# A change to a kernel

A Trainium2 kernel in Tile. Each change is traced through the code before it is run; then its result is given, and at the end why.

## The inputs

The reference program's inputs, by name, type and shape:

~~~text
x: float32 [16, 1024, 256]
adj: int32 [1024, 1024]
L0_gnn_W: float32 [256, 256]
L0_gnn_a: float32 [128]
L1_gnn_W: float32 [256, 256]
L1_gnn_a: float32 [512, 1]
L2_gnn_W: float32 [256, 256]
L2_gnn_a: float32 [4, 128]
L3_gnn_W: float32 [256, 256]
L3_gnn_a: float32 [512, 1]
~~~

## The kernel

This version passes the check below.

~~~python
import math
from contextlib import ExitStack
import concourse.bass as bass
import concourse.tile as tile
from concourse import mybir
from concourse._compat import with_exitstack
from concourse.masks import make_identity
F32 = mybir.dt.float32
BF16 = mybir.dt.bfloat16
I32 = mybir.dt.int32
U8 = mybir.dt.uint8
U16 = mybir.dt.uint16
AF = mybir.ActivationFunctionType
ALU = mybir.AluOpType
AX = mybir.AxisListType
PSUM = bass.MemoryType.PSUM
P = 128
EPS = 1e-5
SHIFT = 60.0
STREAMS = 4
WBUFS = 18
HBUFS = 6
FOUR = (-8, -8, -5, 0, 1, 0, 3, 5, 5, 5, 5, 1, 4, 5, 5, 5, 5, 6, 8, 8, 10)
SHORT = (-4, -4, -4, 0, 1, 0, 3, 5, 5, 5, 5, 1, 4, 5, 5, 5, 5, 6, 8, 8, 10)
NEXT = (-4, -4, -4, 1, 3, 2, 5, 8, 8, 8, 8, 4, 7, 8, 8, 8, 8, 9, 10, 10, 12)
ONE = (2, 2, 2, 3, 4, 3, 5, 7, 7, 7, 7, 4, 7, 8, 8, 8, 8, 8, 11, 11, 12)
SOON = (0, 0, 0, 1, 2, 1, 3, 4, 4, 5, 5, 2, 5, 6, 6, 7, 7, 7, 8, 8, 10)
FIRST = (-4, -4, -4, -2, -0.9, -1, -1, -0.8, -0.8, -0.8, -0.8, 0, 0, 1, 1, 1, 1, 1, 2, 2, 4)
TIGHT = (4, 4, 4, 5, 6, 5, 7, 8, 8, 8, 8, 6, 8, 9, 9, 9, 9, 9, 10, 10, 12)
LAST = (0, 0, 0, 1, 3, 2.8, 2.8, 4, 4, 4, 4, 4, 4, 4, 4, 4, 4, 4, 5, 5, 5)
LATE = (0, 0, 0, 1, 2, 1, 3, 4, 4, 4, 4, 2, 4, 5, 5, 5, 5, 5, 6, 6, 8)
LAYERS = [
    (4, 0.2, 0, 0),
    (1, 0.2, 0, 0),
    (4, 0.2, 128, 1),
    (1, 0.01, 0, 1),
]
@with_exitstack
def kernel_body(ctx: ExitStack, tc: tile.TileContext, x, adj, ws, avs, out):
    nc = tc.nc
    B, N, F = x.shape
    C = N // P
    K = F // P
    HALF = C // 2
    const = ctx.enter_context(tc.tile_pool(name="const", bufs=1))
    ident = const.tile([P, P], F32, name="ident")
    make_identity(nc, ident)
    neghalf = const.tile([P, C], F32, name="neghalf")
    nc.gpsimd.memset(neghalf, -0.5)
    half1 = const.tile([P, 1], F32, name="half1")
    nc.gpsimd.memset(half1, 0.5)
    ones = const.tile([P, P], F32, name="ones")
    nc.gpsimd.memset(ones, 1.0)
    identb = const.tile([P, P], BF16, name="identb")
    masks = [const.tile([P, C, N], U8, name=f"mask{i}") for i in range(2)]
    wx = []
    for l, (H, _, _, _) in enumerate(LAYERS):
        wx.append(const.tile([P, K, F + 2 * H], F32, name=f"wx{l}"))
    nbias = [const.tile([P, 1], F32, name=f"nbias{l}") for l in range(len(LAYERS))]
    rbias = [const.tile([P, 1], F32, name=f"rbias{l}") for l in range(len(LAYERS))]
    cbias = [const.tile([P, 1], F32, name=f"cbias{l}") for l in range(len(LAYERS))]
    shift60 = const.tile([P, 1], F32, name="shift60")
    nc.gpsimd.memset(shift60, SHIFT)
    warm = const.tile([P, 1], F32, name="warm")
    xpool = ctx.enter_context(tc.tile_pool(name="xpool", bufs=STREAMS))
    prep = ctx.enter_context(tc.tile_pool(name="prep", bufs=2))
    small = ctx.enter_context(tc.tile_pool(name="small", bufs=4))
    work = ctx.enter_context(tc.tile_pool(name="work", bufs=2))
    ps_g = ctx.enter_context(tc.tile_pool(name="ps_g", bufs=2, space=PSUM))
    ps = ctx.enter_context(tc.tile_pool(name="ps", bufs=4, space=PSUM))
    dram = ctx.enter_context(tc.tile_pool(name="dram", bufs=4, space=bass.MemoryType.DRAM))
    L = len(LAYERS)
    steps = order_of_steps(B, L)
    xs = {}
    state = [dict() for _ in steps]
    def bank(*shape):
        t = ps.tile([P, 512], F32, name="bank")
        n = math.prod(shape)
        if len(shape) == 1:
            return t[:, 0:n]
        names = "abc"[:len(shape)]
        return t[:, 0:n].rearrange(f"p ({' '.join(names)}) -> p {' '.join(names)}",
                                   **dict(zip(names, shape)))
    def heads_of(t, H):
        return t[..., 0:F + H].rearrange("p c (h d) -> p c h d", h=H)
    def load_weights(l, queue=nc.sync):
        H = LAYERS[l][0]
        for k in range(K):
            queue.dma_start(out=heads_of(wx[l], H)[:, k, :, 0:F // H],
                            in_=ws[l][k * P:(k + 1) * P, :].rearrange("p (h d) -> p h d", h=H))
    def weight_columns(l):
        H, slope, hs, _ = LAYERS[l]
        D = F // H
        st = {}
        def vectors(queue=nc.sync):
            st["a"] = work.tile([P, HALF, H, D], F32, name="w", bufs=WBUFS)
            queue.dma_start(
                out=st["a"][0:1, 2:4],
                in_=bass.AP(tensor=avs[l].tensor, offset=avs[l].offset,
                            ap=[[0, 1], [D, 2], [hs, H], [1, D]]))
        def spread():
            pa = bank(2, H, D)
            nc.tensor.matmul(pa.rearrange("p t h d -> p (t h d)"), lhsT=ones[0:1, :],
                             rhs=st["a"][0:1, 2:4].rearrange("p t h d -> p (t h d)"),
                             start=True, stop=True)
            nc.scalar.activation(st["a"][:, 0:2], pa, AF.Copy)
        def columns(ks=range(K)):
            for k in ks:
                for part in range(2):
                    prod = st["a"][:, 2 + part]
                    wk = heads_of(wx[l], H)[:, k]
                    nc.vector.tensor_mul(prod, wk[:, :, 0:D], st["a"][:, part])
                    nc.vector.tensor_reduce(
                        wk[:, :, D] if part else wx[l][:, k, F + H:F + 2 * H], prod, AX.X, ALU.add)
            if K - 1 not in ks:
                return
            st["sq"] = small.tile([P, K, H], F32, name="sq", bufs=1)
            wd = heads_of(wx[l], H)[:, :, :, D]
            nc.vector.tensor_tensor(st["sq"], wd, wd, op=ALU.mult)
        def bound():
            pn = bank(H)
            for k in range(K):
                nc.tensor.matmul(pn, lhsT=ones, rhs=st["sq"][:, k, :], start=(k == 0),
                                 stop=(k == K - 1))
            top = small.tile([P, 1], F32, name="top", bufs=1)
            nc.vector.tensor_reduce(top, pn, AX.X, ALU.max)
            nc.gpsimd.tensor_tensor(top, top, half1, op=ALU.pow)
            nc.gpsimd.tensor_scalar(cbias[l], top, 16.01, None, op0=ALU.mult)
            nc.gpsimd.tensor_scalar(nbias[l], top, -16.01 * slope, None, op0=ALU.mult)
            nc.gpsimd.tensor_scalar(rbias[l], top, -16.01 * (1.0 - slope), SHIFT,
                                    op0=ALU.mult, op1=ALU.add)
        def vectors_down():
            a = st["a"] = const.tile([P, K, 2 * H], F32, name=f"down{l}")
            if H > 1:
                nc.gpsimd.memset(a, 0.0)
            for part, column in ((1, 0), (0, H)):
                for h in range(H):
                    for k in range(K):
                        if h * D // P <= k <= ((h + 1) * D - 1) // P:
                            lo = max(h * D, k * P)
                            size = min((h + 1) * D, (k + 1) * P) - lo
                            nc.sync.dma_start(
                                out=a[lo - k * P:lo - k * P + size, k, column + h:column + h + 1],
                                in_=bass.AP(tensor=avs[l].tensor,
                                            offset=avs[l].offset + h * hs + part * D + lo - h * D,
                                            ap=[[1, size], [1, 1]]))
        def turned():
            pt = bank(K, K, P)
            for k in range(K):
                wk = heads_of(wx[l], H)[:, k, :, 0:D]
                size = min(D, P)
                for lo in range(0, F, size):
                    h, d = divmod(lo, D)
                    nc.tensor.matmul(pt[lo % P:lo % P + size, lo // P, k, :],
                                     lhsT=wk[:, h, d:d + size], rhs=ident, start=True, stop=True)
            st["wT"] = work.tile([P, K, K, P], F32, name="w", bufs=WBUFS)
            nc.scalar.activation(st["wT"], pt, AF.Copy)
        def products():
            pw = bank(K, 2 * H)
            for k in range(K):
                for d in range(K):
                    nc.tensor.matmul(pw[:, k, :], lhsT=st["wT"][:, d, k, :], rhs=st["a"][:, d, :],
                                     start=(d == 0), stop=(d == K - 1))
            wd = heads_of(wx[l], H)[:, :, :, D]
            nc.scalar.activation(wd, pw[:, :, 0:H], AF.Copy)
            nc.scalar.activation(wx[l][:, :, F + H:F + 2 * H], pw[:, :, H:2 * H], AF.Copy)
            st["sq"] = small.tile([P, K, H], F32, name="sq", bufs=1)
            nc.gpsimd.tensor_tensor(st["sq"], wd, wd, op=ALU.mult)
        if l > 0:
            return vectors_down, turned, products, bound
        return vectors, spread, columns, bound
    pairs = {}
    def mask_rows(c):
        st = {}
        def fetch_rows():
            st["raw"] = work.tile([P, N], I32, name="w", bufs=WBUFS)
            nc.sync.dma_start(out=st["raw"], in_=adj.rearrange("(p c) j -> p c j", p=P)[:, c])
        def sign():
            st["sgn"] = work.tile([P, 2, N], BF16, name="w", bufs=WBUFS)
            nc.vector.tensor_scalar(st["sgn"][:, 0], st["raw"], -1.0, 1.0, op0=ALU.max,
                                    op1=ALU.min)
        def turn():
            if c < HALF:
                if c % 2 == 0:
                    pairs[c // 2] = ps_g.tile([P, 2, C, P], BF16, name="g")
                pm = pairs[c // 2][:, c % 2]
            else:
                pm = ps.tile([P, C, P], BF16, name="bank")
            st["pm"] = pm
            sgn = st["sgn"][:, 0].rearrange("p (q c) -> p c q", c=C)
            for jc in range(C):
                nc.tensor.transpose(pm[:, jc, :], sgn[:, jc, :], identb)
        def positive():
            nc.vector.tensor_scalar(masks[0][:, :, c * P:(c + 1) * P], st["pm"], 0.0, None,
                                    op0=ALU.is_gt)
        def nonzero():
            nc.scalar.activation(masks[1][:, :, c * P:(c + 1) * P], st["pm"], AF.Square)
        return fetch_rows, sign, turn, positive, nonzero
    def load(b, parts=1):
        xs[b] = xpool.tile([P, C, F], F32, name="x")
        xb = x[b].rearrange("(p c) f -> p c f", p=P)
        for i in range(parts):
            q = slice(i * C // parts, (i + 1) * C // parts)
            nc.sync.dma_start(out=xs[b][:, q], in_=xb[:, q])
    def preparation(n):
        b, l = steps[n]
        H, slope, _, _ = LAYERS[l]
        D = F // H
        st = state[n]
        def stats(half):
            if half == 0:
                st["bn"] = small.tile([P, C, 6], F32, name="bn")
            bn = st["bn"]
            for c in range(half * HALF, (half + 1) * HALF):
                nc.vector.bn_stats(bn[:, c, :], xs[b][:, c, :])
            q = slice(half * HALF, (half + 1) * HALF)
            if n == len(steps) - 1:
                combine(q, nc.vector)
            elif n == 0:
                if half == 1:
                    combine_end(slice(0, HALF), nc.vector)
                combine(q, nc.vector)
            elif H == 1:
                combine(q, nc.gpsimd)
                combine_end(q, nc.gpsimd)
        def combine_all():
            if n == 0:
                combine_end(slice(HALF, C), nc.vector)
            elif H > 1:
                combine(slice(0, C), nc.gpsimd)
                combine_end(slice(0, C), nc.gpsimd)
        def combine(q, engine):
            bn = st["bn"]
            m0, s0, m1, s1 = (bn[:, q, i] for i in (1, 2, 4, 5))
            if q.start == 0:
                st["rstd"] = small.tile([P, C], F32, name="rstd")
                st["shift"] = small.tile([P, C], F32, name="shift")
                st["dev"] = small.tile([P, C], F32, name="dev")
            rstd, shift, dev = (st[i][:, q] for i in ("rstd", "shift", "dev"))
            engine.tensor_tensor(dev, m0, m1, op=ALU.subtract)
            engine.tensor_tensor(dev, dev, dev, op=ALU.mult)
            engine.tensor_scalar(dev, dev, 0.25, EPS, op0=ALU.mult, op1=ALU.add)
            engine.tensor_tensor(rstd, s0, s1, op=ALU.add)
            engine.tensor_scalar(rstd, rstd, 1.0 / F, None, op0=ALU.mult)
            engine.tensor_tensor(rstd, rstd, dev, op=ALU.add)
            nc.gpsimd.tensor_tensor(rstd, rstd, neghalf[:, q], op=ALU.pow)
            engine.tensor_tensor(shift, m0, m1, op=ALU.add)
        def combine_end(q, engine):
            rstd, shift = (st[i][:, q] for i in ("rstd", "shift"))
            engine.tensor_tensor(shift, shift, rstd, op=ALU.mult)
            engine.tensor_scalar(shift, shift, -0.5, None, op0=ALU.mult)
        def normalise(half):
            xn = st["xn", half] = prep.tile([P, K, HALF, P], F32, name="rows", bufs=HBUFS)
            for q in range(HALF):
                c = half * HALF + q
                nc.scalar.activation(xn[:, :, q, :],
                                     xs[b][:, c, :].rearrange("p (k i) -> p k i", k=K), AF.Relu,
                                     bias=st["shift"][:, c:c + 1], scale=st["rstd"][:, c:c + 1])
        def split(half):
            xn = st["xn", half].rearrange("p k q i -> p (k q i)").bitcast(U16)
            bits = prep.tile([P, 2, K * HALF * P], U16, name="rows", bufs=HBUFS)
            nc.scalar.activation(bits, xn.rearrange("p (n s) -> p s n", s=2), AF.Copy)
            st["turned", half] = prep.tile([P, 2, K * HALF, P], U16, name="rows", bufs=HBUFS)
            nc.sync.dma_start_transpose(
                out=st["turned", half].rearrange("p s n i -> p (s n) i"),
                in_=bits.rearrange("p s n -> p (s n)"))
        def merge(half):
            st["hT", half] = prep.tile([P, K, HALF * P], F32, name="rows", bufs=HBUFS)
            nc.scalar.activation(
                st["hT", half].rearrange("p k i -> p (k i)").bitcast(U16).rearrange(
                    "p (n s) -> p n s", s=2),
                st["turned", half].rearrange("p s n i -> p (n i) s"), AF.Copy)
        def transpose(half, k):
            if 1 < n < len(steps) - 1:
                (merge if k else split)(half)
                return
            if k == 0:
                st["hT", half] = prep.tile([P, K, HALF * P], F32, name="rows", bufs=HBUFS)
            pt = bank(HALF, P)
            for q in range(HALF):
                nc.tensor.transpose(pt[:, q, :], st["xn", half][:, k, q, :], ident)
            nc.scalar.activation(st["hT", half][:, k, :], pt.rearrange("p q i -> p (q i)"),
                                 AF.Copy)
        def project(c):
            if c == 0:
                st["whx"] = prep.tile([P, C, F + 2 * H], F32, name="whx", bufs=3)
                st["rcol"] = small.tile([P, C, H], F32, name="rcol")
            half, q = divmod(c, HALF)
            pw = bank(F + 2 * H)
            for k in range(K):
                nc.tensor.matmul(pw, lhsT=st["hT", half][:, k, q * P:(q + 1) * P],
                                 rhs=wx[l][:, k, :], start=(k == 0), stop=(k == K - 1))
            nc.scalar.activation(st["whx"][:, c, :], pw, AF.Copy)
            if q < HALF - 1:
                return
            s = slice(half * HALF, (half + 1) * HALF)
            wh = heads_of(st["whx"], H)[:, s]
            nc.scalar.activation(st["rcol"][:, s], wh[:, :, :, D], AF.Exp, bias=rbias[l],
                                 scale=1.0 - slope)
            nc.scalar.activation(wh[:, :, :, D], wh[:, :, :, D], AF.Exp, bias=nbias[l],
                                 scale=slope)
            nc.gpsimd.tensor_tensor(wh[:, :, :, 0:D], wh[:, :, :, 0:D],
                                    wh[:, :, :, D:D + 1].to_broadcast([P, HALF, H, D]),
                                    op=ALU.mult)
        def factors():
            gcol = st["gcol"] = small.tile([P, C, H], F32, name="gcol")
            nc.scalar.activation(gcol, st["whx"][:, :, F + H:F + 2 * H], AF.Relu, bias=cbias[l])
            nc.scalar.activation(gcol, gcol, AF.Exp, bias=shift60, scale=-(1.0 - slope))
        def rows():
            if n == len(steps) - 1:
                return
            pt = bank(P)[0:C * H]
            nc.tensor.transpose(pt, st["gcol"].rearrange("p c h -> p (c h)"), ident)
            gT = small.tile([C * H, P], F32, name="gT", bufs=2)
            nc.scalar.activation(gT, pt, AF.Copy)
            st["grow"] = dram.tile([H, C, P], F32, name="grow")
            nc.sync.dma_start(out=st["grow"].rearrange("h c i -> c h i"), in_=gT)
        out = [lambda: stats(0), lambda: stats(1), combine_all, lambda: normalise(0), lambda: normalise(1)]
        for half in range(2):
            out += [lambda half=half, k=k: transpose(half, k) for k in range(K)]
            out += [lambda c=c: project(c) for c in range(half * HALF, (half + 1) * HALF)]
        out += [factors, rows, lambda: fetch_heads(n + 1), lambda: None]
        if n == len(steps) - 1:
            st["stats"], st["combined"] = stats, lambda half: combine_end(
                slice(half * HALF, (half + 1) * HALF), nc.vector)
            out[0:3] = [lambda: None] * 3
        return [(at, piece) for at, piece in zip(agenda_of[n], out, strict=True)]
    def direct(n, h):
        return h == 0 and n in (0, len(steps) - 1)
    def fetch(n, h):
        if direct(n, h):
            return
        gs = state[n]["gs", h] = work.tile([P, N], F32, name="gs", bufs=2)
        nc.sync.dma_start(out=gs, in_=state[n]["grow"][h].rearrange("c i -> (c i)")
                          .partition_broadcast(P))
    def broadcast(n, h):
        g = state[n]["g", h] = ps_g.tile([P, N], F32, name="g")
        if direct(n, h):
            for c in range(C):
                nc.tensor.transpose(g[:, c * P:(c + 1) * P],
                                    state[n]["gcol"][:, c, h:h + 1].to_broadcast([P, P]), ident)
            return
        nc.scalar.activation(g, state[n]["gs", h], AF.Copy)
    def weights(n, h, jc):
        parts = 2 if n == len(steps) - 1 else 1
        if parts > 1 and jc:
            return
        js = range(C) if parts > 1 else (jc,)
        for j in js:
            state[n]["w", h, j] = work.tile([P, N], F32, name="w", bufs=WBUFS)
        for i in range(parts):
            s = slice(i * N // parts, (i + 1) * N // parts)
            for j in js:
                nc.vector.scalar_tensor_tensor(
                    state[n]["w", h, j][:, s], state[n]["g", h][:, s],
                    state[n]["rcol"][:, j, h:h + 1],
                    masks[LAYERS[steps[n][1]][3]][:, j, s], op0=ALU.max, op1=ALU.mult)
    def aggregate(n, h, i0, per):
        H = LAYERS[steps[n][1]][0]
        D = F // H
        st = state[n]
        if h == 0 and i0 == 0:
            st["y"] = work.tile([P, C, H, D + 1], F32, name="y")
        acc = bank(per, D + 1)
        cols = P // 2 if H > 1 else P
        for q in range(per):
            for jc in range(C):
                for o in range((i0 + q) * P, (i0 + q + 1) * P, cols):
                    nc.tensor.matmul(acc[o % P:o % P + cols, q, :],
                                     lhsT=st["w", h, jc][:, o:o + cols],
                                     rhs=st["whx"][:, jc, h * (D + 1):(h + 1) * (D + 1)], start=(jc == 0),
                                     stop=(jc == C - 1))
        if n == len(steps) - 1:
            b = steps[n][0]
            y = st["y"][:, i0, 0, 0:D]
            r = small.tile([P, 1], F32, name="rlast")
            nc.vector.reciprocal(r, acc[:, 0, D:D + 1])
            nc.vector.tensor_scalar(y, acc[:, 0, 0:D], r, 0.0, op0=ALU.mult, op1=ALU.max)
            nc.vector.tensor_add(xs[b][:, i0, :], xs[b][:, i0, :], y)
            nc.sync.dma_start(out=out[b].rearrange("(p c) f -> p c f", p=P)[:, i0],
                              in_=xs[b][:, i0, :])
            return
        nc.scalar.activation(st["y"][:, i0:i0 + per, h, :], acc, AF.Copy)
    def slack(n):
        return LAYERS[steps[n + 1][1]][0] == 1
    def finish(n):
        b, l = steps[n]
        H = LAYERS[l][0]
        D = F // H
        st = state[n]
        def views(half):
            s = slice(half * HALF, (half + 1) * HALF)
            return (xs[b][:, s, :].rearrange("p c (h d) -> p (c h) d", h=H),
                    st["y"][:, s, :, 0:D].rearrange("p c h d -> p (c h) d"),
                    st["r"][:, s, :].rearrange("p c h -> p (c h)"))
        def divide():
            st["r"] = small.tile([P, C, H], F32, name="r")
            nc.vector.reciprocal(st["r"], st["y"][:, :, :, D])
        def scaled(half):
            xh, yh, r = views(half)
            rb = r[:, :, None].to_broadcast([P, HALF * H, D])
            if l < L - 1:
                e = st["e", half] = prep.tile([P, HALF * H, D], F32, name="rows",
                                                    bufs=HBUFS)
                if H > 1 and slack(n):
                    nc.vector.scalar_tensor_tensor(e, yh, 0.0, rb, op0=ALU.min, op1=ALU.mult)
            nc.gpsimd.tensor_tensor(yh, yh, rb, op=ALU.mult)
            if l < L - 1 and not (H > 1 and slack(n)):
                nc.gpsimd.tensor_scalar(e, yh, 0.0, -3.0e38, op0=ALU.min, op1=ALU.max)
        def exponential(half):
            if l < L - 1:
                nc.scalar.activation(st["e", half], st["e", half], AF.Exp)
        def add(half):
            xh, yh, r = views(half)
            if l < L - 1:
                e = st["e", half]
                nc.vector.scalar_tensor_tensor(e, e, -1.0, yh, op0=ALU.add, op1=ALU.max)
                nc.gpsimd.tensor_add(xh, xh, e)
                return
            if n == len(steps) - 4:
                nc.gpsimd.tensor_scalar(yh, yh, 0.0, 3.0e38, op0=ALU.max, op1=ALU.min)
                nc.gpsimd.tensor_add(xh, xh, yh)
                return
            nc.vector.scalar_tensor_tensor(xh, yh, 0.0, xh, op0=ALU.max, op1=ALU.add)
        def store(half):
            nc.sync.dma_start(
                out=out[b].rearrange("(p c) f -> p c f", p=P)[:, half * HALF:(half + 1) * HALF],
                in_=xs[b][:, half * HALF:(half + 1) * HALF, :])
            if half == 1 and b + STREAMS < B:
                load(b + STREAMS)
        if n == len(steps) - 3:
            def early(half):
                xh, yh, r = views(half)
                rb = r[:, :, None].to_broadcast([P, HALF * H, D])
                e = st["e", half] = prep.tile([P, HALF * H, D], F32, name="rows", bufs=HBUFS)
                nc.vector.scalar_tensor_tensor(e, yh, 0.0, rb, op0=ALU.min, op1=ALU.mult)
                if half == 0:
                    exponential(half)
                nc.vector.tensor_tensor(yh, yh, rb, op=ALU.mult)
            def late(half):
                xh, yh, r = views(half)
                e = st["e", half]
                nc.vector.scalar_tensor_tensor(e, e, -1.0, yh, op0=ALU.add, op1=ALU.max)
                nc.vector.tensor_add(xh, xh, e)
            def begin():
                divide()
                early(0)
                late(0)
                state[-1]["stats"](0)
                early(1)
                state[-1]["combined"](0)
            def end():
                late(1)
                state[-1]["stats"](1)
                state[-1]["combined"](1)
            return [(-1, begin), (1, lambda: exponential(1)), (1, end)]
        at = (0, 0, 0, 0, 1, 1, 1) if slack(n) and H > 1 else (0, 0, 1, 1, 2, 2, 3)
        return list(zip(at, (divide, lambda: scaled(0), lambda: scaled(1), lambda: exponential(0),
                             lambda: exponential(1), lambda: add(0), lambda: add(1)))) + (
                    [(4, lambda: store(0)), (4, lambda: store(1))] if l == L - 1 else [])
    def groups(n):
        if LAYERS[steps[n][1]][0] == 1:
            return [(0, i, 1) for i in range(C)]
        return [(h, i, HALF) for h in range(LAYERS[steps[n][1]][0]) for i in (0, HALF)]
    tiles = [(n, h, jc) for n, (b, l) in enumerate(steps) for h in range(LAYERS[l][0])
             for jc in range(C)]
    place = {t: i for i, t in enumerate(tiles)}
    done = {"tiles": 0, "g": 0, "gs": 0, "rows": 0, "free": 0, "prepared": 0}
    agenda = []
    def prepare(upto):
        while agenda and agenda[0][0] <= upto:
            _, n, piece, last = agenda.pop(0)
            piece()
            if last:
                done["prepared"] = n + 1
    def plan(n):
        new = preparation(n)
        agenda.extend((at, n, piece, i == len(new) - 1) for i, (at, piece) in enumerate(new))
        agenda.sort(key=lambda a: a[:2])
    def fetch_heads(below=0):
        done["rows"] = max(done["rows"], below)
        while done["gs"] < min(done["g"] + 2 * C, len(tiles)):
            n, h, _ = tiles[done["gs"]]
            if n >= done["rows"]:
                break
            fetch(n, h)
            done["gs"] += C
    def emit_heads(i):
        while done["g"] <= min(i + C // 2, done["tiles"] + C, len(tiles) - 1):
            n, h, _ = tiles[done["g"]]
            if n >= done["prepared"]:
                break
            broadcast(n, h)
            done["g"] += C
            fetch_heads()
    def emit_tiles(upto, must=False):
        while done["tiles"] < min(upto, len(tiles)):
            i = done["tiles"]
            if i == done["g"] and tiles[i][0] >= done["prepared"] and must:
                prepare(max(a[0] for a in agenda if a[1] == tiles[i][0]))
            emit_heads(i)
            if i >= done["g"]:
                return
            weights(*tiles[i])
            done["tiles"] += 1
    last, agenda_of = {}, []
    for n, (b, l) in enumerate(steps):
        free = -99
        if b % STREAMS in last:
            over = last[b % STREAMS] + 1
            free = 8 * over + (8 if l == 0 else 2 if LAYERS[steps[over][1]][0] == 1 else 4)
        last[b % STREAMS] = n
        start = 8 * (n - 2)
        kind = ONE if LAYERS[l][0] == 1 else SOON if n < 3 else FOUR
        if kind is FOUR and free > start + kind[0]:
            kind = SHORT if slack(n - 2) else NEXT
        if kind is ONE and free > start + kind[0]:
            kind = TIGHT
        if free > start + kind[0]:
            kind = LATE
            start = max(free, agenda_of[-1][0] + 5, start - LATE[7])
        if n == len(steps) - 1:
            kind, start = LAST, 8 * (n - 1)
        agenda_of.append([start + k for k in kind] if n > 1 else FIRST)
        if n > 2:
            assert agenda_of[n][7] >= 8 * (n - 2)
            assert agenda_of[n][3] >= agenda_of[n - 1][12]
    ending = []
    later = {}
    with tc.manual_schedule():
        blocks = [mask_rows(c) for c in range(C)]
        layer = [weight_columns(l) for l in range(L)]
        layer[0][0](nc.scalar)
        load(0, 2)
        load_weights(0)
        for c in range(C):
            blocks[c][0]()
        load(1)
        load_weights(1)
        for i in range(2, STREAMS):
            load(i)
        for l in range(1, L):
            layer[l][0]()
        nc.scalar.activation(warm, half1, AF.Exp)
        nc.vector.tensor_copy(identb, ident)
        layer[0][1]()
        first = [piece for _, piece in preparation(0)]
        order = (
            [first[0], first[1], first[3], lambda: layer[0][2](range(1)), first[2],
             lambda: layer[0][2](range(1, K)), first[5], first[6], first[4], layer[0][3]]
            + [blocks[c][1] for c in range(4)]
            + [first[7], first[8], blocks[0][2], blocks[4][1], blocks[5][1], blocks[0][3],
               first[9], first[10], blocks[1][2], blocks[6][1], blocks[7][1], blocks[1][3],
               first[11], first[12], blocks[2][2], blocks[0][4],
               lambda: prepare(-4), first[13], first[14], blocks[1][4], blocks[2][3],
               blocks[3][2], first[15], first[16], blocks[3][3]]
            + [first[17], blocks[4][2], first[18], first[19], lambda: emit_heads(0),
               blocks[5][2], blocks[6][2], blocks[4][3], blocks[4][4], blocks[5][3], blocks[5][4],
               blocks[6][3], blocks[7][2], blocks[2][4], blocks[3][4], blocks[7][3],
               lambda: prepare(-2), blocks[6][4], lambda: prepare(-1), blocks[7][4]])
        plan(1)
        planned = 2
        done["prepared"] = 1
        for piece in order:
            piece()
        emit_tiles(C, must=True)
        prepare(-0.5)
        for i in range(2, STREAMS):
            load_weights(i)
        for l, at in ((1, 2), (2, 8 * 3 + 4), (3, 8 * 5 + 4)):
            for i, piece in zip((0, 1, 7), layer[l][1:]):
                later[at + i] = piece
        for n in range(len(steps)):
            for k, (h, i0, per) in enumerate(groups(n)):
                while planned < len(steps) and min(
                        a[0] for a in agenda_of[planned:planned + 2]) <= 8 * n + k:
                    plan(planned)
                    planned += 1
                while ending and ending[0][0] < k:
                    ending.pop(0)[1]()
                emit_tiles(place[n, h, C - 1] + 1, must=True)
                aggregate(n, h, i0, per)
                if i0 + per == C:
                    done["free"] = place[n, h, C - 1] + 1
                while ending and ending[0][0] <= k:
                    ending.pop(0)[1]()
                upto = min(done["tiles"] + (6 if per > 1 else 3), done["free"] + WBUFS)
                emit_heads(upto - 1 + (C // 2 if per == 1 and k >= C - 2 else 0))
                if 8 * n + k in later:
                    later[8 * n + k]()
                prepare(8 * n + k)
                emit_tiles(upto)
            for _, piece in ending:
                piece()
            ending = finish(n) if n < len(steps) - 1 else []
def order_of_steps(B, L):
    depth = B // STREAMS * L
    one = [[(k // L * STREAMS + s, k % L) for k in range(depth)] for s in range(STREAMS)]
    turns = [0, 1, 2, 0, 3, 1, 2] + [0, 3, 1, 0, 2, 1, 3, 2] * (depth // 2 - 1) + [3]
    return [one[s].pop(0) for s in turns]
_OUT = ((16, 1024, 256), "float32")
def kernel(**inputs):
    import numpy as np
    import concourse.bacc as bacc
    from concourse.bass_utils import run_bass_kernel_spmd
    nc = bacc.Bacc("TRN2", target_bir_lowering=False, num_devices=1)
    arrays, aps = {}, {}
    for name, a in inputs.items():
        a = np.ascontiguousarray(a)
        arrays[f"in_{name}"] = a
        aps[name] = nc.dram_tensor(f"in_{name}", a.shape, mybir.dt.from_np(a.dtype),
                                   kind="ExternalInput").ap()
    out = nc.dram_tensor("out_0", _OUT[0], mybir.dt.from_np(np.dtype(_OUT[1])),
                         kind="ExternalOutput").ap()
    with tile.TileContext(nc) as tc:
        kernel_body(tc, aps["x"], aps["adj"], [aps[f"L{l}_gnn_W"] for l in range(4)],
                         [aps[f"L{l}_gnn_a"] for l in range(4)], out)
    r = run_bass_kernel_spmd(nc, [arrays], core_ids=[0])
    return r.results[0]["out_0"]
~~~

## The check

Each version is built for the chip and then run in the instruction-level simulator with its race detector on. The run must end, and the outputs must be finite and agree with the reference within bounds. A version can fail by a data race, a semaphore race, a deadlock, NaN or inf, wrong values, a read of memory that it has not written, or a refusal by the build. The simulator fills memory that was never written with NaN and refuses most reads of bytes that still belong to an earlier tile. Tile gives a tile its slot at its first write; tiles of one tag take their slots in the order in which the code first writes them, while other ready work may be reordered; a deadlock over slots is found when the kernel is built. The race detector takes semaphore waits and drains, with what follows from them, as order. Queue order serves between TensorE's matmuls and transposes, except in the row-tile case below; on another engine it does not order a compute instruction's write after an earlier compute instruction's read, whatever the distance. It also counts as data races, when nothing orders them, two engines on one PSUM bank and 32-partition quadrant, reads included; two matmuls from different row tiles of one tiling mode into one bank and quadrant; and two Pool instructions in which different Q7 cores both read or both write the same 16 partitions, the cores being counted from each operand's start partition. A wait on an engine's compute instruction covers its earlier compute instructions. Most reads of SBUF or PSUM bytes last written under another tensor's name are refused, padding included.

## Change 1, to the kernel above

~~~diff
--- before.py
+++ after.py
@@ -27,6 +27,7 @@
 SOON = (0, 0, 0, 1, 2, 1, 3, 4, 4, 5, 5, 2, 5, 6, 6, 7, 7, 7, 8, 8, 10)
 FIRST = (-4, -4, -4, -2, -0.9, -1, -1, -0.8, -0.8, -0.8, -0.8, 0, 0, 1, 1, 1, 1, 1, 2, 2, 4)
 TIGHT = (4, 4, 4, 5, 6, 5, 7, 8, 8, 8, 8, 6, 8, 9, 9, 9, 9, 9, 10, 10, 12)
+FIFTH = (-13, -13, -13, -10, -9, -10, -8, -6, -6, -6, -6, -9, -8, -5, -5, -5, -5, -4, 8, 8, 10)
 LAST = (0, 0, 0, 1, 3, 2.8, 2.8, 4, 4, 4, 4, 4, 4, 4, 4, 4, 4, 4, 5, 5, 5)
 LATE = (0, 0, 0, 1, 2, 1, 3, 4, 4, 4, 4, 2, 4, 5, 5, 5, 5, 5, 6, 6, 8)
 LAYERS = [
@@ -519,10 +520,12 @@
         if free > start + kind[0]:
             kind = LATE
             start = max(free, agenda_of[-1][0] + 5, start - LATE[7])
+        if n == 4:
+            kind, start = FIFTH, 16
         if n == len(steps) - 1:
             kind, start = LAST, 8 * (n - 1)
         agenda_of.append([start + k for k in kind] if n > 1 else FIRST)
-        if n > 2:
+        if n > 4:
             assert agenda_of[n][7] >= 8 * (n - 2)
             assert agenda_of[n][3] >= agenda_of[n - 1][12]
     ending = []
@@ -573,7 +576,7 @@
         for n in range(len(steps)):
             for k, (h, i0, per) in enumerate(groups(n)):
                 while planned < len(steps) and min(
-                        a[0] for a in agenda_of[planned:planned + 2]) <= 8 * n + k:
+                        a[0] for a in agenda_of[planned:planned + 3]) <= 8 * n + k:
                     plan(planned)
                     planned += 1
                 while ending and ending[0][0] < k:
~~~

### Trace

1. Hunks in order.
 - `FIFTH` is a new agenda tuple with no storage of its own.
 - `if n == 4: kind, start = FIFTH, 16` moves preparation(4), touching tags `bn`, `rstd`, `shift`, `dev`, `rows` (6), `whx` (3), `rcol`, `gcol` (4 each) and PSUM `bank`.
 - The asserts now start at n=5.
 - The planning window widens from two entries to three.

2. Step order. `turns` begins 0,1,2,0,3,1,2,0, so the steps are 0:(0,0), 1:(1,0), 2:(2,0), 3:(0,1), 4:(3,0), 5:(1,1), 6:(2,1), 7:(0,2). Does step 4 depend on an earlier result? It is layer 0 of batch 3; x[3] comes from `for i in range(2, STREAMS): load(i)`, and wx[0] with its biases is built before the loop. The first to change xs[3] is finish(4). Early reading has its data.

3. Tuple length and internal order. FIFTH has 21 entries, and preparation returns 3+2+2·(2+4)+4 = 21, so `strict=True` holds. Times:
 - 3: both stats and combine_all.
 - 6: normalise(0), split(0).
 - 7: normalise(1) (index 4), split(1) (index 11).
 - 8: merge(0), merge(1).
 - 10: project 0-3; 11: project 4-7; 12: factors.
 - 24: rows and fetch; 26: last.
 
 The stable sort on `(at, n)` keeps index order at ties, so each producer precedes its consumer.

4. Is plan(4) called by time 3? At t=0 the window from 2 starts with 0, and plan(2) runs. At t=3 the window [3:6] holds first entries 12, 3, 26, so plan(3) runs; then [4:7] gives 3, so plan(4) runs. The old window [3:5] would also have found the 3. Remaining early plans only append timed closures. The window never empties while `planned < len(steps)`.

5. Asserts. n=5 is ONE from 24 (free is 20): agenda_of[5][7] = 31 ≥ 24, and [3] = 27 ≥ 8. Step 5 does not take LATE, so `agenda_of[-1][0] + 5` does not pick up FIFTH. The skipped n=3 and n=4 asserts guarded ordering, so the pools need tracing.

6. `whx`, 3 buffers. n=3 uses TIGHT from 8, with project(0) at 16; n=2 projects at 4. First writes are therefore steps 0,1,2,4,3,5,6,7. Could step 4 at t=10 wait on a later reader? Its slot is step 0's, whose last aggregate is t=7. Step 3 at 16 takes step 1's, last read at 15. Step 5 at 31 takes step 2's, finished at 23. Step 6 at 39 can take step 3's (done 31), and even step 4's is read for the last time by the aggregate at 39, emitted before `prepare(8 * n + k)`. No cycle.

7. `rows`, 6 buffers, taken by strict rotation as the worst case. Step 2 writes xn0, bits0, turned0 (1), xn1, bits1, turned1 (2), hT0 (3), hT1 (5). Step 4's three at t=6 follow turned0 (merged 3), xn1, bits1. At t=7 they follow turned1 (merged 5), hT0 (projected by 5), and hT1, whose last projects are at 7 but sort first as (7,2). finish(0) has no slack: e0 at 8 reuses xn0; hT0 and hT1 reuse bits0 and turned0, the latter read by merge(0) just before; e1 at 9 reuses xn1.

8. Next trips on `rows`. Step 3 at 13 and 14 reuses bits1, turned1, e0 (added 10), hT0 (10), hT1 (11), e1 (added 11). Its hT0 at 15, finish(1)'s e0 at 16, hT1 at 16 and e1 at 17 reuse xn0, bits0, turned0 (merged 15), xn1. Every release comes earlier in code.

9. Small tags. With 4 buffers, step 4 is the fourth user and step 3 the fifth, taking step 0's. Step 4's `gcol` lives from 12 to rows at 24; the next claims by steps 5 and 6 take those of 1 and 2. Step 7 projects at 45, after step 4's rcol is last read. `bank` tiles are evacuated inside each piece.

10. Bookkeeping. Could heads be fetched before `grow` exists? Rows and fetch stay at 24, and the last piece at 26, as under FOUR (16+8, 16+8, 16+10). Step 3 sets prepared=4 at 20, step 4 sets 5 at 26, so it never falls. `grow` order stays 3 then 4.

11. DMA transposes. All come from `nc.sync.dma_start_transpose`, one issuing stream, which is not the two-stream corruption in the Trainium skill's DMA page. Reads of `turned` and rewrites of slots are ordinary tile accesses, for which Tile emits waits.

12. Weighing: no fault was met. The riskiest new access is step 4's `whx` write at 10, ahead of step 3's; it closes because `aggregate(n, h, i0, per)` for step 0 ended at 7 and step 3 waits only on step 1. Values are unchanged, since only emission time moves. The forecast is a pass.

Verdict before the run: it passes the check (chance of passing: 93 in 100).

### Result

The version passed the check.

## Why change 1 passed

A near version deadlocked:

~~~text
DeadlockException: Deadlock detected!
Tile w_2859 (needed by I-2860, InstActivation from kernel.py::158) is waiting for a slot of tag 'w' (without tag= or offset=, a tile's tag is its name) of pool 'work' (bufs=18); all of that tag's slots are held by w_2502, w_2504, w_2572, w_2574, w_2580, w_2582, w_2584, w_2586, w_2654, w_2656, w_2728, w_2730, w_2732, w_2734, w_2736, w_2738, w_2760, w_2762.
If the tiles on a line above must be live at the same time, raise bufs= for their tag or give some of them another tag.
  line 618, in kernel: with tile.TileContext(nc) as tc:
~~~

From that version to this one:

~~~diff
--- before.py
+++ after.py
@@ -28,5 +28,5 @@
 FIRST = (-4, -4, -4, -2, -0.9, -1, -1, -0.8, -0.8, -0.8, -0.8, 0, 0, 1, 1, 1, 1, 1, 2, 2, 4)
 TIGHT = (4, 4, 4, 5, 6, 5, 7, 8, 8, 8, 8, 6, 8, 9, 9, 9, 9, 9, 10, 10, 12)
-FIFTH = (-10, -10, -10, -8, -7, -8, -5, -4, -4, -4, -4, -7, -4, -3, -3, -3, -3, -2, 4, 4, 5)
+FIFTH = (-13, -13, -13, -10, -9, -10, -8, -6, -6, -6, -6, -9, -8, -5, -5, -5, -5, -4, 8, 8, 10)
 LAST = (0, 0, 0, 1, 3, 2.8, 2.8, 4, 4, 4, 4, 4, 4, 4, 4, 4, 4, 4, 5, 5, 5)
 LATE = (0, 0, 0, 1, 2, 1, 3, 4, 4, 4, 4, 2, 4, 5, 5, 5, 5, 5, 6, 6, 8)
~~~

The place nearest to breaking is tag `w`, with 18 slots. `weights` tiles share it with `st["wT"]`, which `turned` writes for layer 2 at time 28, before that trip's `emit_tiles(upto)`. `done["free"]` stays 96 through step 3, whose eight tiles are read until time 31, and the cap `done["free"] + WBUFS` is 114.

Here the final 10 of `FIFTH` sets `done["prepared"]` to 5 at 26. Until then `if n >= done["prepared"]` holds emission at 104. It reaches 107 at 26 and 110 at 27. At 28 `turned` finds 14 tiles held and takes the fifteenth slot. Emission then goes to 113, filling 18 with `wT`; `products` reads `wT` at 29, before the last tile up to 114.

The near version ended with 5, so step 4 was prepared at 21. Emission runs 104, 106, 112, then 114 at 24: tiles 96 to 113 hold all 18 slots. `turned` at 28 needs a nineteenth, while the aggregates that would release step 3's tiles come later in code. The message shows an activation waiting on `w` with 18 holders. It does not name layer 2; the count does. The deciding rules are slots in order of first write, which comes from the stated check, and each engine's written order, which `tc.manual_schedule()` fixes in this kernel; the count comes from the code. The near version produced no program.

On a chip. No chip run of this version is shown, and a pass in the simulator leaves that open.

The trace in hindsight. Step 10 came nearest: it put "the last piece at 26, as under FOUR", which is the number that holds weight emission at 104 tiles. It used that only for head fetching and for `prepared` never falling. Tag `w`, which the trace never counts, was the tight pool: 14 slots held when `turned` arrives at 28. Step 12 named step 4's `whx` write at 10 as the riskiest access; its closing facts recount correctly, but the near run broke elsewhere. The pass settles the `whx`, `rows` and small-tag questions for slots in this build.

To carry over. When a preparation's final agenda time moves, recount how many weight tiles the lookahead can emit under `done["free"] + WBUFS`, and whether another user of the same tag, such as `st["wT"]`, must find a slot before those tiles are released.
